# A change to a kernel

A Trainium2 kernel in raw Bass. Each change is traced through the code before it is run; then its result is given, and at the end why.

## The inputs

The reference program's inputs, by name, type and shape:

~~~text
x: float32 [3327, 128]
adj: float32 [3327, 3327]
L0_gnn_W: float32 [128, 128]
L0_gnn_b: float32 [128]
L1_gnn_Wq: float32 [1024, 128]
L1_gnn_Wk: float32 [1024, 128]
L1_gnn_Wv: float32 [1024, 128]
L1_gnn_Wo: float32 [128, 1024]
L2_gnn_W: float32 [128, 128]
L2_gnn_b: float32 [128]
L3_gnn_weight: float32 [128, 128]
L3_gnn_att_src: float32 [1, 128]
L3_gnn_att_dst: float32 [1, 128]
~~~

## The kernel

This version passes the check below. Parts that the changes do not touch are left out, as marked.

~~~python
from contextlib import ExitStack
import concourse.bass as bass
from concourse import mybir
F32 = mybir.dt.float32
F32R = mybir.dt.float32r
ALU = mybir.AluOpType
ACT = mybir.ActivationFunctionType
AX = mybir.AxisListType
P = 128
N = 3327
F = 128
BLOCKS = -(-N // P)
NP = BLOCKS * P
FULL = (BLOCKS - 1) * P
LAST = N - FULL
HALF = BLOCKS // 2
HEADS = 8
BATCHES = 128
QCOLS = HEADS * F
VG = HEADS + 1
SCALE = float(F) ** -0.5
EPS = 1e-5
BANK = 512
# ... lines 24 to 26 left out
SCORE_ROWS = KROWS + SPLITS
LOWER = P // 2
GROUPS = NP * P
VROWS = NP + 2
# ... lines 31 to 36 stand in the diff
DVE_SLOTS = 2
ADJ_PARTS = ((0, 7), (7, 13), (13, 19), (19, BLOCKS))
FINISH_AT = 9
HIGH, BOUND, ADJ_BOUND = 30.0, 40.0, 5.0
# ... lines 41 to 44 left out
class Chain:
    def __init__(self, eng, sem):
        self.eng, self.sem, self.n = eng, sem, 0
    def __call__(self, ins):
        self.n += 1
        ins.then_inc(self.sem, 1)
        self.eng.wait_ge(self.sem, self.n)
class Memory:
    def __init__(self, nc, stack):
        self.nc, self.stack, self.used = nc, stack, []
        stack.callback(self.clear)
    def clear(self):
        if self.used:
            self.nc.clear_and_free_semaphores(self.used)
            self.nc.all_engine_barrier()
    def sb(self, name, shape, dt=F32):
        return self.stack.enter_context(self.nc.sbuf_tensor(name, list(shape), dt))
    def sem(self, name):
        self.used.append(self.nc.alloc_semaphore(name))
        return self.used[-1]
    def sems(self, name, n):
        return [self.sem(f"{name}{k}") for k in range(n)]
def bcast(ap, n):
    p, a = ap.shape
    return ap.unsqueeze(2).to_broadcast([p, a, n])
def inverse_root(nc, link, root, tmp, value):
    v = nc.vector
    link(v.reciprocal(root, root))
    link(v.tensor_tensor(tmp, root, root, ALU.mult))
    link(v.tensor_tensor(tmp, tmp, value, ALU.mult))
    link(v.tensor_scalar(tmp, tmp, -0.5, 1.5, ALU.mult, ALU.add))
    link(v.tensor_tensor(root, root, tmp, ALU.mult))
def layer_norm(nc, dve, link, x, sq, norm):
    v = nc.vector
    stat, tmp, rstd = norm.stat, norm.tmp, norm.rstd
# ... lines 80 to 84 left out
    v.tensor_scalar(stat[:, :], stat[:, :], 1.0 / F, EPS, ALU.mult, ALU.add).then_inc(norm.var_ready, 1)
    dve.wait_ge(norm.root_ready, 1)
    inverse_root(nc, link, rstd[:, :], tmp[:, :], stat[:, :])
    v.tensor_tensor(x[:, :, :], x[:, :, :], bcast(rstd[:, :], F), ALU.mult).then_inc(norm.done, 1)
def layer_norm_root(nc, act, norm):
    act.wait_ge(norm.var_ready, 1)
    nc.scalar.activation(norm.rstd[:, :], norm.stat[:, :], ACT.Sqrt).then_inc(norm.root_ready, 1)
class Norm:
    def __init__(self, mem, name):
# ... lines 94 to 99 stand in the diff
        tail = mem.sb("o_tail", [VG, P])
        zeroed, ident_made, loaded = mem.sem("zeroed"), mem.sem("ident_made"), mem.sem("setup_loaded")
        block = stack.enter_context(nc.Block())
        @block.gpsimd
        def _(pool):
            nc.gpsimd.memset(keep.ident[:, :], 0.0).then_inc(ident_made, 1)
            pool.wait_ge(ident_made, 1)
            nc.gpsimd.affine_select(out=keep.ident[:, :], in_=keep.ident[:, :], compare_op=ALU.not_equal,
                                    fill=1.0, base=0, pattern=[[-1, P]],
                                    channel_multiplier=1).then_inc(ident_made, 1)
        @block.vector
        def _(dve):
            nc.vector.memset(keep.x[96:P, BLOCKS - 1, :], 0.0).then_inc(zeroed, 1)
            nc.vector.memset(tail[:, :], 1.0).then_inc(zeroed, 1)
            nc.vector.memset(keep.ones[:, :], 1.0)
        @block.sync
        def _(sp):
            sp.dma_start(keep.bias0[:, :], b0.partition_broadcast(P)).then_inc(loaded, LOAD)
            sp.dma_start(keep.bias2[:, :], b2.partition_broadcast(P)).then_inc(loaded, LOAD)
            sp.dma_start(keep.att_src[:, :], att_src[0].partition_broadcast(P)).then_inc(loaded, LOAD)
            sp.dma_start(keep.att_dst[:, :], att_dst.rearrange("a f -> f a")).then_inc(loaded, LOAD)
# ... lines 121 to 126 left out
def adjacency_phase(nc, keep, adj, adj_t):
    regular = adj[0:FULL].rearrange("(i p) m -> i p m", p=P)
    flat_t = adj_t.rearrange("i p j q -> i p (j q)")
    with ExitStack() as stack:
        mem = Memory(nc, stack)
        nat = [mem.sb(f"nat{b}", [P, NP]) for b in range(2)]
        tr = [mem.sb(f"tr{b}", [P, NP]) for b in range(2)]
        positive, floor, tmp = (mem.sb("row_" + x, [P, BLOCKS]) for x in ("positive", "floor", "tmp"))
        degrees, roots = mem.sem("degrees"), mem.sem("roots")
        loaded = mem.sems("adj_loaded", 2)
        padded, summed = mem.sem("adj_padded"), mem.sem("adj_summed")
        turned = mem.sems("half_turned", 2)
        copied = mem.sems("half_copied", 2)
        stored = mem.sems("adj_stored", 2)
        chain = mem.sem("adj_chain")
        block = stack.enter_context(nc.Block())
        @block.sync
        def _(sp):
            def load(i, b):
                sp.dma_start(nat[b][:, 0:N], regular[i]).then_inc(loaded[b], LOAD)
# ... lines 147 to 235 left out
        mem = Memory(nc, stack)
        w = mem.sb(name + "w", [P, F])
        w_t = mem.sb(name + "w_t", [P, F])
        x_t = mem.sb(name + "x_t", [P, BLOCKS, P])
        z = mem.sb(name + "z", [P, BLOCKS, F])
        tile = [mem.sb(f"{name}tile{b}", [P, BLOCKS, P]) for b in range(2)]
        tmp = [mem.sb(f"{name}tmp{b}", [P, F]) for b in range(2)]
        norm = Norm(mem, name)
        w_loaded, turned, copied = mem.sem(name + "w_loaded"), mem.sem(name + "turned"), mem.sem(name + "copied")
        projected, z_ready = mem.sem(name + "projected"), mem.sem(name + "z_ready")
        loaded, acc_ready = mem.sems(name + "loaded", 2), mem.sems(name + "acc_ready", 2)
        added, scaled, done = mem.sems(name + "added", 2), mem.sems(name + "scaled", 2), mem.sems(name + "done", 2)
        chain = mem.sem(name + "chain")
        ps = keep.ps
        w_col = NP
        acc = [ps[:, BANK * b:BANK * b + F] for b in range(2)]
        block = stack.enter_context(nc.Block())
        @block.sync
        def _(sp):
            sp.dma_start(w[:, :], weight).then_inc(w_loaded, LOAD)
            with sp.Fori(0, BLOCKS // 2) as t:
                for b in range(2):
                    sp.wait_ge(acc_ready[b], t)
                    sp.dma_start(tile[b][:, :, :].rearrange("p j q -> p (j q)"),
                                 flat_t[2 * t + b]).then_inc(loaded[b], LOAD)
# ... lines 261 to 323 left out
        def _(act):
            layer_norm_root(nc, act, norm)
def projection_phase(nc, keep, weights, parts_of, norms_of, v_ext):
    with ExitStack() as stack:
        mem = Memory(nc, stack)
        w = mem.sb("wqkv", [P, 3, HEADS, F])
        w_t = mem.sb("wqkv_t", [P, 3, HEADS, P])
        x_t = mem.sb("qkv_x_t", [P, NP])
        parts = [mem.sb(f"qk_parts{b}", [P, SPLITS, HEADS, P]) for b in range(PART_BUFS)]
        norm = [mem.sb(f"qk_norm{b}", [P, P]) for b in range(PART_BUFS)]
        square = [mem.sb(f"qk_square{b}", [P, HEADS, P]) for b in range(2)]
        v_rows = [mem.sb(f"v_rows{b}", [P, BANK, VG]) for b in range(2)]
        w_loaded, x_turned, w_turned = mem.sem("wqkv_loaded"), mem.sem("qkv_x_turned"), mem.sem("wqkv_turned")
        x_copied, w_copied, ones_set = mem.sem("qkv_x_copied"), mem.sem("wqkv_copied"), mem.sem("v_ones_set")
        projected, rounded, squared = mem.sem("qk_projected"), mem.sem("qk_rounded"), mem.sem("qk_squared")
        rested, normed = mem.sem("qk_rested"), mem.sem("qk_normed")
        stored = mem.sems("qk_stored", PART_BUFS)
        v_projected, v_copied, v_stored = mem.sem("v_projected"), mem.sem("v_copied"), mem.sems("v_stored", 2)
        ps = keep.ps
# ... lines 343 to 356 left out
        block = stack.enter_context(nc.Block())
# ... lines 358 to 442 left out
        def _(pool):
            for b in range(2):
                nc.gpsimd.memset(v_rows[b][:, :, HEADS:VG], 1.0).then_inc(ones_set, 1)
# ... lines 446 to 476 left out
        mem = Memory(nc, stack)
        nat = mem.sb("max_nat", [P, NP])
# ... lines 479 to 483 left out
        padded, loaded = mem.sem("max_padded"), mem.sems("max_loaded", 2)
# ... lines 485 to 487 left out
        ps = keep.ps
        pairs = BATCHES // 2
        blocks_of = [(j, min(4, 24 - j)) for j in range(0, 24, 4)] + [(24, 1), (25, 1)]
        block = stack.enter_context(nc.Block())
# ... lines 492 to 525 left out
        def _(pool):
            nc.gpsimd.memset(nat[:, N:NP], 0.0).then_inc(padded, 1)
        @block.scalar
        def _(act):
            act.wait_ge(padded, 1)
            with act.Fori(0, BLOCKS) as i:
                act.wait_ge(nat_loaded, (i + 1) * (3 * LOAD))
                nc.scalar.activation(nat[:, :], nat[:, :], ACT.Copy, scale=2.0 / SCALE).then_inc(nat_scaled, 1)
# ... lines 534 to 566 left out
        mem = Memory(nc, stack)
# ... lines 568 to 572 left out
        mosts, most_known, chain = mem.sem("b_mosts"), mem.sem("b_most_known"), mem.sem("b_chain")
        block = stack.enter_context(nc.Block())
        @block.sync
        def _(sp):
            sp.dma_start(k_len[:, :], k_norms[0:BATCHES * N].rearrange("(d n) -> d n", n=N)).then_inc(k_loaded, LOAD)
            sp.dma_start(q_len[:, :], q_norms[0:BATCHES * N].rearrange("(d n) -> d n", n=N)).then_inc(q_loaded, LOAD)
# ... lines 579 to 598 left out
        def _(act):
            act.wait_ge(squared, 1)
            nc.scalar.activation(q_len[:, :], q_len[:, :], ACT.Sqrt).then_inc(rooted, 1)
        @block.gpsimd
        def _(pool):
            pool.wait_ge(mosts, 2)
            nc.gpsimd.partition_all_reduce(all_most[:, :], most[:, :], P, bass.bass_isa.ReduceOp.max).then_inc(most_known, 1)
def shift_phase(nc, keep, top, q_shift):
    with ExitStack() as stack:
        mem = Memory(nc, stack)
        part = [mem.sb(f"s_part{s}", [P, NP]) for s in range(SPLITS)]
        rounded, rested, stored = mem.sem("s_rounded"), mem.sem("s_rested"), mem.sem("s_stored")
        block = stack.enter_context(nc.Block())
        @block.sync
        def _(sp):
            sp.wait_ge(rounded, 1)
            sp.dma_start(q_shift[0], part[0][:, :]).then_inc(stored, LOAD)
            sp.wait_ge(rested, 1)
            sp.dma_start(q_shift[1], part[1][:, :]).then_inc(stored, LOAD)
            sp.wait_ge(stored, SPLITS * LOAD)
        @block.vector
        def _(dve):
            v = nc.vector
            v.tensor_scalar(part[0][:, :].bitcast(F32R), top[:, :], -1.0, None, ALU.mult).then_inc(rounded, 1)
            dve.wait_ge(rounded, 1)
            v.scalar_tensor_tensor(out=part[1][:, :].bitcast(F32R), in0=top[:, :], scalar=-1.0,
                                   in1=part[0][:, :].bitcast(F32R), op0=ALU.mult, op1=ALU.subtract).then_inc(rested, 1)
def attention_phase(nc, keep, group, pool_blocks, adj_t, k_parts, q_parts, q_shift, v_ext, o_rows):
# ... lines 627 to 637 left out
    pairs = chunks * turns
# ... lines 639 to 665 left out
    half = width // 2
    tiles = [(LOWER, BANK, half), (0, 0, 0)]
    with ExitStack() as stack:
        mem = Memory(nc, stack)
        adj_c = mem.sb(name + "adj", [P, BLOCKS, width])
# ... lines 671 to 677 left out
        loaded, v_loaded, cleared = mem.sems(name + "loaded", 2), mem.sems(name + "v_loaded", 2), mem.sem(name + "cleared")
        scores_ready = mem.sems(name + "scores_ready", 2)
        factored, added, sums_exped, scores_exped, multiplied, batch_summed = (mem.sem(name + x) for x in (
            "factored", "added", "sums_exped", "scores_exped", "multiplied", "batch_summed"))
        acc_read, stored = mem.sem(name + "acc_read"), mem.sem(name + "stored")
        ps = keep.ps
        per_load = len(tiles) * (K_LOADS + Q_LOADS + 1) * LOAD
        per_store = 4 * LOAD
        acc = [ps[:, BANK * (6 + b):BANK * (6 + b) + acc_cols] for b in range(2)]
# ... lines 687 to 701 left out
        block = stack.enter_context(nc.Block())
        @block.sync
        def _(sp):
            def load(d, b, at):
                for row, _, begin in tiles:
                    cols = bass.ds(at + begin, half)
                    load_k(sp, k_tile[b], row, k_of[d], loaded[b])
                    load_q(sp, q_tile[b], row, half, q_of[d, :, cols], loaded[b])
                    sp.dma_start(q_tile[b][row + KROWS:row + SCORE_ROWS, :], shift_of[d, :, cols]
                                 ).then_inc(loaded[b], LOAD)
# ... lines 712 to 853 left out
        def _(pool):
            for b in range(2):
                nc.gpsimd.memset(k_tile[b][:, :], 1.0).then_inc(cleared, 1)
            if n_pool:
                with pool.Fori(0, chunks) as c:
                    with pool.Fori(0, turns) as t:
                        for k in range(units):
                            b, j = divmod(k, BLOCKS)
                            if by_pool[j]:
# ... lines 863 to 865 left out
                                nc.gpsimd.tensor_tensor(flat(k), flat(k), adj_c[:, j, :],
                                                        ALU.mult).then_inc(multiplied, 1)
        @block.vector
        def _(dve):
            v = nc.vector
            def finish(b, batch):
                dve.wait_ge(batch_summed, batch)
                v.tensor_copy(o_tile[b][:, :], acc[b]).then_inc(acc_read, 1)
            v.memset(ps[:, BANK * 6:], 1.0).then_inc(cleared, 1)
            dve.wait_ge(cleared, 3)
            with dve.Fori(0, chunks) as c:
                with dve.Fori(0, turns) as t:
                    for k in range(units):
# ... lines 879 to 882 left out
                        if not by_pool[j]:
                            dve.wait_ge(scores_ready[False], batch * n_dve + (dve_rank[j] + 1))
                            v.scalar_tensor_tensor(
                                out=halves(flat(k)), in0=score(j), scalar=SCALE / 2, in1=halves(adj_c[:, j, :]),
                                op0=ALU.mult, op1=ALU.add
                            ).then_inc(added, 1)
                        if j == FINISH_AT:
# ... lines 890 to 1054 stand in the diff
                pe.wait_ge(tau_ready, i + 1)
                for lo, to in ((0, 7 * BANK - NP), (7 * BANK - NP, DEN_COLS)):
                    for g in range(4):
                        ins = nc.tensor.matmul(ps[32 * g:32 * (g + 1), NP + lo:NP + to], ones[0:rows, :],
                                               tau[i % 2][0:rows, DEN_COLS * g + lo:DEN_COLS * g + to],
                                               start=begin, stop=end, skip_group_check=True)
                ins.then_inc(summed, 1)
                pe.wait_ge(both_ready, i + 1)
                for at in range(0, NP, BANK):
                    to = min(at + BANK, NP)
                    ins = nc.tensor.matmul(ps[:, at:to], h[0:rows, i, :], both[i % 2][0:rows, at:to],
                                           start=begin and to < NP, stop=end, skip_group_check=True)
# ... lines 1067 to 1075 stand in the diff
            for k in range(rest // P):
# ... lines 1077 to 1104 stand in the diff
                nc.gpsimd.memset(nat[b][:, N:NP], 1.0).then_inc(padded, 1)
            nc.gpsimd.memset(den_of[:, :], 0.0).then_inc(padded, 1)
            nc.gpsimd.memset(ones[:, :], 1.0).then_inc(padded, 1)
        @block.vector
# ... lines 1109 to 1130 stand in the diff
                b, rows = i % 2, rows_of[i]
# ... lines 1132 to 1141 stand in the diff
                v.tensor_tensor(both[b][0:rows, :], tau[b][0:rows, :], nat_i[0:rows, :], ALU.mult).then_inc(both_ready, 1)
                if i >= 1:
# ... lines 1144 to 1162 stand in the diff
        self.x = mem.sb("x", [P, BLOCKS, F])
        self.ident = mem.sb("ident", [P, P])
        self.ones = mem.sb("ones", [P, 1])
        self.bias0, self.bias2 = mem.sb("bias0", [P, F]), mem.sb("bias2", [P, F])
        self.att_src, self.att_dst = mem.sb("att_src", [P, F]), mem.sb("att_dst", [P, 1])
        self.rowsum, self.absmax = mem.sb("rowsum", [P, BLOCKS]), mem.sb("absmax", [P, BLOCKS])
        self.deg0, self.deg2 = mem.sb("deg0", [P, BLOCKS]), mem.sb("deg2", [P, BLOCKS])
def program(nc, x, adj, w0, b0, wq, wk, wv, wo, w2, b2, w3, att_src, att_dst, out):
    def scratch(name, shape, dt=F32):
        return nc.dram_tensor(name, shape, dt).ap()
    adj_t = scratch("adj_t", (BLOCKS, P, BLOCKS, P))
# ... lines 1174 to 1176 left out
    v_ext, o_rows = scratch("v_ext", (2 * P, VROWS, VG)), scratch("o_rows", (VG, GROUPS))
    with ExitStack() as stack:
        keep = Kept(Memory(nc, stack))
# ... lines 1180 to 1191 left out
            shift_phase(nc, keep, top, q_shift)
        with nc.If(bounded < 1):
            for group in reversed(CHUNK_GROUPS):
                attention_phase(nc, keep, group, (), adj_t, k_parts, q_parts, q_shift, v_ext, o_rows)
# ... lines 1196 to 1204 stand in the diff
    import numpy as np
    import concourse.bacc as bacc
    from concourse.bass_utils import run_bass_kernel_spmd
    nc = bacc.Bacc("TRN2", target_bir_lowering=False, num_devices=1)
# ... lines 1209 to 1217 left out
~~~

## The check

Each version is built for the chip and then run in the instruction-level simulator with its race detector on. The run must end, and the outputs must be finite and agree with the reference within bounds. A version can fail by a data race, a semaphore race, a deadlock, NaN or inf, wrong values, a read of memory that it has not written, or a refusal by the build. The simulator fills memory that was never written with NaN and refuses most reads of bytes that still belong to an earlier tile.

## Change 1, to the kernel above

~~~diff
--- before.py
+++ after.py
@@ -31,6 +31,9 @@
 LOAD = 16
 PART_BUFS = 4
 EDGE_LOADS = 3
+TILE_BUFS = 3
+ACC_BUFS = 3
+O_BUFS = 6
 DEN_COLS = 6 * P
 LEAK = 0.2
 CHUNK_GROUPS = ((0, 2, 7), (14, 2, 6))
@@ -94,6 +97,37 @@
         self.stat, self.tmp, self.rstd = (mem.sb(f"{name}_{x}", [P, BLOCKS]) for x in ("stat", "tmp", "rstd"))
         self.var_ready, self.root_ready, self.done = (mem.sem(f"{name}_{x}") for x in (
             "var_ready", "root_ready", "norm_done"))
+class RowNorm:
+    def __init__(self, mem, name, group):
+        self.group = group
+        self.stats, self.moments = mem.sb(name + "_stats", [P, BLOCKS, 6]), mem.sb(name + "_moments", [P, BLOCKS, 2])
+        self.var, self.rstd, self.tmp = (mem.sb(f"{name}_{x}", [P, BLOCKS]) for x in ("var", "rstd", "tmp"))
+        self.var_ready, self.root_ready, self.normed = (mem.sem(f"{name}_{x}") for x in (
+            "var_ready", "root_ready", "normed"))
+    def blocks(self, t):
+        return range(self.group * t, self.group * (t + 1))
+    def columns(self, tile, t):
+        return tile[:, self.group * t:self.group * (t + 1)]
+    def moments_of(self, nc, link, x, t):
+        v, last = nc.vector, self.blocks(t)[-1]
+        for i in self.blocks(t):
+            ins = v.bn_stats(self.stats[:, i, :], x[:, i, :])
+        link(ins)
+        for i in self.blocks(t):
+            ins = v.bn_aggr(self.moments[:, i, :], self.stats[:, i, :])
+        link(ins)
+        var = self.moments[:, self.blocks(t)[0]:last + 1, 1:2].rearrange("p i a -> p (i a)")
+        v.tensor_scalar(self.columns(self.var, t), var, EPS, None, ALU.add).then_inc(self.var_ready, 1)
+    def root(self, nc, act, t):
+        act.wait_ge(self.var_ready, t + 1)
+        nc.scalar.activation(self.columns(self.rstd, t), self.columns(self.var, t), ACT.Sqrt).then_inc(self.root_ready, 1)
+    def scale(self, nc, dve, link, x, t):
+        dve.wait_ge(self.root_ready, t + 1)
+        inverse_root(nc, link, self.columns(self.rstd, t), self.columns(self.tmp, t), self.columns(self.var, t))
+        for i in self.blocks(t):
+            ins = nc.vector.tensor_scalar(x[:, i, :], x[:, i, :], self.moments[:, i, 0:1], self.rstd[:, i:i + 1],
+                                          ALU.subtract, ALU.mult)
+        ins.then_inc(self.normed, 1)
 def setup_phase(nc, keep, x_in, b0, b2, att_src, att_dst, o_rows):
     with ExitStack() as stack:
         mem = Memory(nc, stack)
@@ -890,165 +924,334 @@
                             finish(1 - b, batch)
             dve.wait_ge(stored, (chunks * BATCHES - 2) * per_store)
             finish(1, chunks * BATCHES)
-def output_phase(nc, keep, wo, o_rows):
+class Second:
+    def __init__(self, mem):
+        self.w = mem.sb("g2w", [P, F])
+        self.z = mem.sb("g2z", [P, BLOCKS, F])
+        self.tile = [mem.sb(f"g2tile{b}", [P, BLOCKS, P]) for b in range(TILE_BUFS)]
+        self.w_loaded, self.loaded = mem.sem("g2w_loaded"), mem.sems("g2loaded", TILE_BUFS)
+    def load(self, sp, adj_t, i):
+        b = i % TILE_BUFS
+        sp.dma_start(self.tile[b][:, :, :].rearrange("p j q -> p (j q)"), adj_t[i].rearrange("p j q -> p (j q)")
+                     ).then_inc(self.loaded[b], LOAD)
+class Edge:
+    def __init__(self, mem):
+        self.w, self.w_t = mem.sb("e_w", [P, F]), mem.sb("e_w_t", [P, F])
+        self.att, self.by_dst = mem.sb("e_att", [P, P]), mem.sb("e_by_dst", [P, P])
+        self.h = mem.sb("e_h", [P, BLOCKS, F])
+        self.dst = mem.sb("e_dst", [P, NP])
+        self.src = mem.sb("e_src", [P, BLOCKS])
+        self.nat = [mem.sb(f"e_nat{b}", [P, NP]) for b in range(EDGE_LOADS)]
+        self.w_loaded, self.loaded = mem.sem("e_w_loaded"), mem.sems("e_loaded", EDGE_LOADS)
+    def load(self, sp, adj, i):
+        b = i % EDGE_LOADS
+        if i < BLOCKS - 1:
+            sp.dma_start(self.nat[b][:, 0:N], adj[P * i:P * (i + 1)]).then_inc(self.loaded[b], LOAD)
+        else:
+            sp.dma_start(self.nat[b][0:112, 0:N], adj[FULL:FULL + 112]).then_inc(self.loaded[b], LOAD)
+            sp.dma_start(self.nat[b][112:LAST, 0:N], adj[FULL + 112:N]).then_inc(self.loaded[b], LOAD)
+def output_phase(nc, keep, wo, o_rows, adj_t, w2, second):
     x = keep.x
     rows = o_rows.rearrange("h (i r c) -> i r h c", r=P, c=P)
+    pairs = BLOCKS // 2
     with ExitStack() as stack:
         mem = Memory(nc, stack)
         w = mem.sb("wo", [P, P, HEADS])
         w_t = mem.sb("wo_t", [P, HEADS, F])
-        o = [mem.sb(f"o_rows{b}", [P, VG, P]) for b in range(2)]
+        o = [mem.sb(f"o_rows{b}", [P, VG, P]) for b in range(O_BUFS)]
         inv = [mem.sb(f"o_inv{b}", [P, P]) for b in range(2)]
         o_t = [mem.sb(f"o_t{b}", [P, HEADS, P]) for b in range(2)]
-        sq = mem.sb("wo_sq", [P, BLOCKS, F])
-        norm = Norm(mem, "wo")
+        x_t = [mem.sb(f"o_x_t{b}", [P, 2 * P]) for b in range(2)]
+        norm = RowNorm(mem, "wo", 2)
         w_loaded, w_turned, w_copied = mem.sem("wo_loaded"), mem.sem("wo_turned"), mem.sem("wo_copied")
-        loaded, inverted, scaled = mem.sems("o_loaded", 2), mem.sems("o_inverted", 2), mem.sems("o_scaled", 2)
-        turned, copied = mem.sems("o_turned", 2), mem.sems("o_copied", 2)
-        projected, added = mem.sems("o_projected", 2), mem.sems("o_added", 2)
+        loaded = mem.sems("o_loaded", O_BUFS)
+        inverted, scaled, turned, copied, projected, added = (mem.sem("o_" + n) for n in (
+            "inverted", "scaled", "turned", "copied", "projected", "added"))
+        x_turned, x_copied, xw_done, z_ready = (mem.sem("o_" + n) for n in ("x_turned", "x_copied", "xw_done", "z_ready"))
         chain = mem.sem("wo_chain")
         ps = keep.ps
+        x_bank, xw_bank = ps[:, 6 * BANK:6 * BANK + 2 * P], ps[:, 7 * BANK:7 * BANK + 2 * F]
         block = stack.enter_context(nc.Block())
         @block.sync
         def _(sp):
             sp.dma_start(w[:, :, :].rearrange("p c h -> p (c h)"), wo).then_inc(w_loaded, LOAD)
-            with sp.Fori(0, BLOCKS // 2) as t:
-                for b in range(2):
-                    sp.wait_ge(turned[b], t)
-                    sp.dma_start(o[b][:, :, :], rows[2 * t + b]).then_inc(loaded[b], LOAD)
+            for i in range(BLOCKS):
+                if i >= O_BUFS:
+                    sp.wait_ge(turned, i - O_BUFS + 1)
+                sp.dma_start(o[i % O_BUFS][:, :, :], rows[i]).then_inc(loaded[i % O_BUFS], LOAD)
+                if i == O_BUFS - 1:
+                    sp.dma_start(second.w[:, :], w2).then_inc(second.w_loaded, LOAD)
+                    for b in range(TILE_BUFS):
+                        second.load(sp, adj_t, b)
         @block.tensor
         def _(pe):
+            def turn_x(t):
+                pe.wait_ge(norm.normed, t + 1)
+                if t:
+                    pe.wait_ge(x_copied, t)
+                for b in range(2):
+                    ins = nc.tensor.transpose(x_bank[:, P * b:P * (b + 1)], x[:, 2 * t + b, :], keep.ident[:, :])
+                ins.then_inc(x_turned, 1)
+            def project(t):
+                pe.wait_ge(x_copied, t + 1)
+                if t:
+                    pe.wait_ge(z_ready, t)
+                for b in range(2):
+                    ins = nc.tensor.matmul(xw_bank[:, F * b:F * (b + 1)], x_t[t % 2][:, P * b:P * (b + 1)],
+                                           second.w[:, :], start=True, stop=True)
+                ins.then_inc(xw_done, 1)
             pe.wait_ge(w_loaded, LOAD)
             for h in range(HEADS):
                 ins = nc.tensor.transpose(ps[:, P * h:P * (h + 1)], w[:, :, h], keep.ident[:, :])
             ins.then_inc(w_turned, 1)
             pe.wait_ge(w_copied, 1)
-            with pe.Fori(0, BLOCKS // 2) as t:
-                for b in range(2):
-                    pe.wait_ge(scaled[b], t + 1)
-                    pe.wait_ge(copied[b], t)
+            pe.wait_ge(second.w_loaded, LOAD)
+            for t in range(pairs):
+                for i in (2 * t, 2 * t + 1):
+                    pe.wait_ge(scaled, i + 1)
+                    if i >= 2:
+                        pe.wait_ge(copied, i - 1)
                     for h in range(HEADS):
-                        at = QCOLS * b + P * h
-                        ins = nc.tensor.transpose(ps[:, at:at + P], o[b][:, h, :], keep.ident[:, :])
-                    ins.then_inc(turned[b], 1)
-                for b in range(2):
-                    pe.wait_ge(copied[b], t + 1)
-                    pe.wait_ge(added[b], t)
-                    at = BANK * (4 + b)
+                        at = QCOLS * (i % 2) + P * h
+                        ins = nc.tensor.transpose(ps[:, at:at + P], o[i % O_BUFS][:, h, :], keep.ident[:, :])
+                    ins.then_inc(turned, 1)
+                for i in (2 * t, 2 * t + 1):
+                    pe.wait_ge(copied, i + 1)
+                    if i >= 2:
+                        pe.wait_ge(added, i - 1)
+                    at = BANK * (4 + i % 2)
                     for h in range(HEADS):
-                        ins = nc.tensor.matmul(ps[:, at:at + F], o_t[b][:, h, :], w_t[:, h, :],
+                        ins = nc.tensor.matmul(ps[:, at:at + F], o_t[i % 2][:, h, :], w_t[:, h, :],
                                                start=h == 0, stop=h == HEADS - 1)
-                    ins.then_inc(projected[b], 1)
+                    ins.then_inc(projected, 1)
+                if t >= 1:
+                    turn_x(t - 1)
+                if t >= 2:
+                    project(t - 2)
+            turn_x(pairs - 1)
+            project(pairs - 2)
+            project(pairs - 1)
         @block.scalar
         def _(act):
-            act.wait_ge(w_copied, 1)
-            with act.Fori(0, BLOCKS // 2) as t:
-                for b in range(2):
-                    act.wait_ge(turned[b], t + 1)
-                    act.wait_ge(projected[b], t)
-                    nc.scalar.activation(o_t[b][:, :, :].rearrange("p h r -> p (h r)"),
-                                         ps[:, QCOLS * b:QCOLS * (b + 1)], ACT.Copy).then_inc(copied[b], 1)
-            layer_norm_root(nc, act, norm)
+            def copy_x(t):
+                act.wait_ge(x_turned, t + 1)
+                if t >= 2:
+                    act.wait_ge(xw_done, t - 1)
+                nc.scalar.activation(x_t[t % 2][:, :], x_bank, ACT.Copy).then_inc(x_copied, 1)
+            for t in range(pairs):
+                for i in (2 * t, 2 * t + 1):
+                    act.wait_ge(turned, i + 1)
+                    if i >= 2:
+                        act.wait_ge(projected, i - 1)
+                    nc.scalar.activation(o_t[i % 2][:, :, :].rearrange("p h r -> p (h r)"),
+                                         ps[:, QCOLS * (i % 2):QCOLS * (i % 2 + 1)], ACT.Copy).then_inc(copied, 1)
+                if t >= 1:
+                    copy_x(t - 1)
+                norm.root(nc, act, t)
+            copy_x(pairs - 1)
         @block.vector
         def _(dve):
             v = nc.vector
+            link = Chain(dve, chain)
+            def divide(i):
+                row = o[i % O_BUFS]
+                dve.wait_ge(loaded[i % O_BUFS], (i // O_BUFS + 1) * LOAD)
+                v.reciprocal(inv[i % 2][:, :], row[:, HEADS, :]).then_inc(inverted, 1)
+                dve.wait_ge(inverted, i + 1)
+                v.tensor_tensor(row[:, 0:HEADS, :], row[:, 0:HEADS, :],
+                                inv[i % 2][:, :].unsqueeze(1).to_broadcast([P, HEADS, P]), ALU.mult).then_inc(scaled, 1)
+            def scale_z(t):
+                dve.wait_ge(xw_done, t + 1)
+                v.tensor_tensor(second.z[:, 2 * t:2 * t + 2, :], xw_bank.rearrange("p (i f) -> p i f", f=F),
+                                bcast(keep.deg2[:, 2 * t:2 * t + 2], F), ALU.mult).then_inc(z_ready, 1)
             dve.wait_ge(w_turned, 1)
             v.tensor_copy(w_t[:, :, :].rearrange("p h f -> p (h f)"), ps[:, 0:QCOLS]).then_inc(w_copied, 1)
-            with dve.Fori(0, BLOCKS // 2) as t:
-                for b in range(2):
-                    dve.wait_ge(loaded[b], (t + 1) * LOAD)
-                    v.reciprocal(inv[b][:, :], o[b][:, HEADS, :]).then_inc(inverted[b], 1)
-                    dve.wait_ge(inverted[b], t + 1)
-                    v.tensor_tensor(o[b][:, 0:HEADS, :], o[b][:, 0:HEADS, :],
-                                    inv[b][:, :].unsqueeze(1).to_broadcast([P, HEADS, P]),
-                                    ALU.mult).then_inc(scaled[b], 1)
-                for b in range(2):
-                    x_i = x[:, bass.ds(2 * t + b, 1), :].rearrange("p a f -> p (a f)")
-                    dve.wait_ge(projected[b], t + 1)
-                    v.tensor_tensor(x_i, ps[:, BANK * (4 + b):BANK * (4 + b) + F], x_i, ALU.add).then_inc(added[b], 1)
-            for b in range(2):
-                dve.wait_ge(added[b], BLOCKS // 2)
-            layer_norm(nc, dve, Chain(dve, chain), x, sq, norm)
-def edge_phase(nc, keep, adj, weight, out):
-    regular = adj[0:FULL].rearrange("(i p) m -> i p m", p=P)
-    x = keep.x
+            divide(0)
+            divide(1)
+            for t in range(pairs):
+                if t + 1 < pairs:
+                    divide(2 * t + 2)
+                    divide(2 * t + 3)
+                for i in (2 * t, 2 * t + 1):
+                    dve.wait_ge(projected, i + 1)
+                    at = BANK * (4 + i % 2)
+                    v.tensor_tensor(x[:, i, :], ps[:, at:at + F], x[:, i, :], ALU.add).then_inc(added, 1)
+                dve.wait_ge(added, 2 * t + 2)
+                norm.moments_of(nc, link, x, t)
+                norm.scale(nc, dve, link, x, t)
+                if t >= 2:
+                    scale_z(t - 2)
+            scale_z(pairs - 2)
+            scale_z(pairs - 1)
+def second_phase(nc, keep, adj_t, adj, w3, second, edge):
+    x, deg, bias = keep.x, keep.deg2, keep.bias2
+    pairs = BLOCKS // 2
     with ExitStack() as stack:
         mem = Memory(nc, stack)
-        w, w_t = mem.sb("e_w", [P, F]), mem.sb("e_w_t", [P, F])
-        x_t = mem.sb("e_x_t", [P, NP])
-        h = mem.sb("e_h", [P, BLOCKS, F])
-        dst = mem.sb("e_dst", [P, NP])
-        att, by_dst = mem.sb("e_att", [P, P]), mem.sb("e_by_dst", [P, P])
-        src, low_src = mem.sb("e_src", [P, BLOCKS]), mem.sb("e_low_src", [P, BLOCKS])
+        tmp = [mem.sb(f"g2tmp{b}", [P, F]) for b in range(2)]
+        x_t = [mem.sb(f"g2x_t{b}", [P, 2 * P]) for b in range(2)]
+        by_src = [mem.sb(f"g2by_src{b}", [P, 2, F]) for b in range(2)]
+        norm = RowNorm(mem, "g2", 2)
+        acc_ready, added, scaled, done = (mem.sem("g2" + n) for n in ("acc_ready", "added", "scaled", "done"))
+        att_set, w_turned, w_copied, by_dst_done, by_dst_copied = (mem.sem("g2" + n) for n in (
+            "att_set", "w_turned", "w_copied", "by_dst_done", "by_dst_copied"))
+        x_turned, x_copied, h_done, h_copied, by_src_set, src_summed = (mem.sem("g2" + n) for n in (
+            "x_turned", "x_copied", "h_done", "h_copied", "by_src_set", "src_summed"))
+        chain = mem.sem("g2chain")
+        ps = keep.ps
+        acc = [ps[:, BANK * b:BANK * b + F] for b in range(ACC_BUFS)]
+        x_bank, h_bank, dst_bank = (ps[:, BANK * b:BANK * b + 2 * P] for b in (ACC_BUFS, ACC_BUFS + 1, ACC_BUFS + 2))
+        w_bank = ps[:, BANK * 7:BANK * 7 + P]
+        block = stack.enter_context(nc.Block())
+        @block.sync
+        def _(sp):
+            sp.dma_start(edge.w[:, :], w3).then_inc(edge.w_loaded, LOAD)
+            for i in range(TILE_BUFS, BLOCKS):
+                sp.wait_ge(acc_ready, i - TILE_BUFS + 1)
+                second.load(sp, adj_t, i)
+            for b in range(EDGE_LOADS):
+                edge.load(sp, adj, b)
+        @block.tensor
+        def _(pe):
+            def turn_x(t):
+                pe.wait_ge(norm.normed, t + 1)
+                if t:
+                    pe.wait_ge(x_copied, t)
+                for b in range(2):
+                    ins = nc.tensor.transpose(x_bank[:, P * b:P * (b + 1)], x[:, 2 * t + b, :], keep.ident[:, :])
+                ins.then_inc(x_turned, 1)
+            def project(t):
+                pe.wait_ge(x_copied, t + 1)
+                if t:
+                    pe.wait_ge(h_copied, 2 * t)
+                for b in range(2):
+                    nc.tensor.matmul(h_bank[:, F * b:F * (b + 1)], x_t[t % 2][:, P * b:P * (b + 1)], edge.w_t[:, :],
+                                     start=True, stop=True)
+                nc.tensor.matmul(dst_bank, edge.by_dst[:, :], x_t[t % 2][:, :], start=True, stop=True).then_inc(h_done, 1)
+            for i in range(BLOCKS):
+                b, t = i % TILE_BUFS, i // 2
+                pe.wait_ge(second.loaded[b], (i // TILE_BUFS + 1) * LOAD)
+                if i >= ACC_BUFS:
+                    pe.wait_ge(added, i - ACC_BUFS + 1)
+                for j in range(BLOCKS):
+                    ins = nc.tensor.matmul(acc[i % ACC_BUFS], second.tile[b][:, j, :], second.z[:, j, :],
+                                           start=j == 0, stop=j == BLOCKS - 1)
+                ins.then_inc(acc_ready, 1)
+                if i == 0:
+                    pe.wait_ge(edge.w_loaded, LOAD)
+                    nc.tensor.transpose(w_bank, edge.w[:, :], keep.ident[:, :]).then_inc(w_turned, 1)
+                elif i == 1:
+                    pe.wait_ge(att_set, 1)
+                    pe.wait_ge(w_copied, 1)
+                    nc.tensor.matmul(w_bank, edge.w[:, :], edge.att[:, :], start=True, stop=True).then_inc(by_dst_done, 1)
+                elif i == 3:
+                    pe.wait_ge(by_dst_copied, 1)
+                if i % 2 and t >= 1:
+                    turn_x(t - 1)
+                if i % 2 and t >= 2:
+                    project(t - 2)
+            project(pairs - 2)
+            turn_x(pairs - 1)
+            project(pairs - 1)
+        @block.scalar
+        def _(act):
+            def copy_x(t):
+                act.wait_ge(x_turned, t + 1)
+                if t >= 2:
+                    act.wait_ge(h_done, t - 1)
+                nc.scalar.activation(x_t[t % 2][:, :], x_bank, ACT.Copy).then_inc(x_copied, 1)
+            def copy_h(t):
+                act.wait_ge(h_done, t + 1)
+                nc.scalar.activation(edge.h[:, 2 * t:2 * t + 2, :].rearrange("p i f -> p (i f)"), h_bank, ACT.Copy
+                                     ).then_inc(h_copied, 1)
+                nc.scalar.activation(edge.dst[:, 2 * P * t:2 * P * (t + 1)], dst_bank, ACT.Copy).then_inc(h_copied, 1)
+            for t in range(pairs):
+                if t >= 1:
+                    copy_x(t - 1)
+                if t >= 2:
+                    copy_h(t - 2)
+                norm.root(nc, act, t)
+            copy_h(pairs - 2)
+            copy_x(pairs - 1)
+            copy_h(pairs - 1)
+        @block.vector
+        def _(dve):
+            v = nc.vector
+            link = Chain(dve, chain)
+            def sum_src(t):
+                dve.wait_ge(h_copied, 2 * t + 2)
+                v.tensor_tensor(by_src[t % 2][:, :, :], edge.h[:, 2 * t:2 * t + 2, :],
+                                keep.att_src[:, :].unsqueeze(1).to_broadcast([P, 2, F]), ALU.mult).then_inc(by_src_set, 1)
+                dve.wait_ge(by_src_set, t + 1)
+                v.reduce_sum(edge.src[:, 2 * t:2 * t + 2], by_src[t % 2][:, :, :], AX.X).then_inc(src_summed, 1)
+            v.tensor_copy(edge.att[:, :], keep.att_dst[:, :].to_broadcast([P, P])).then_inc(att_set, 1)
+            for i in range(BLOCKS):
+                b, t = i % 2, i // 2
+                dve.wait_ge(acc_ready, i + 1)
+                v.tensor_tensor(tmp[b][:, :], acc[i % ACC_BUFS], second.z[:, i, :], ALU.add).then_inc(added, 1)
+                dve.wait_ge(added, i + 1)
+                v.scalar_tensor_tensor(out=tmp[b][:, :], in0=tmp[b][:, :], scalar=deg[:, i:i + 1], in1=bias[:, :],
+                                       op0=ALU.mult, op1=ALU.add).then_inc(scaled, 1)
+                dve.wait_ge(scaled, i + 1)
+                v.scalar_tensor_tensor(out=x[:, i, :], in0=tmp[b][:, :], scalar=0.0, in1=x[:, i, :],
+                                       op0=ALU.max, op1=ALU.add).then_inc(done, 1)
+                if i == 0:
+                    dve.wait_ge(w_turned, 1)
+                    v.tensor_copy(edge.w_t[:, :], w_bank).then_inc(w_copied, 1)
+                if b == 0:
+                    continue
+                dve.wait_ge(done, i + 1)
+                norm.moments_of(nc, link, x, t)
+                norm.scale(nc, dve, link, x, t)
+                if t == 0:
+                    dve.wait_ge(by_dst_done, 1)
+                    v.tensor_copy(edge.by_dst[:, :], w_bank).then_inc(by_dst_copied, 1)
+                if t >= 3:
+                    sum_src(t - 3)
+            for t in range(pairs - 3, pairs):
+                sum_src(t)
+def edge_phase(nc, keep, adj, out, edge):
+    x, h, dst, src, nat = keep.x, edge.h, edge.dst, edge.src, edge.nat
+    with ExitStack() as stack:
+        mem = Memory(nc, stack)
+        low_src = mem.sb("e_low_src", [P, BLOCKS])
         ones = mem.sb("e_ones", [P, 32])
-        nat = [mem.sb(f"e_nat{b}", [P, NP]) for b in range(EDGE_LOADS)]
-        edge = [mem.sb(f"e_edge{b}", [P, NP]) for b in range(2)]
+        edges = [mem.sb(f"e_edge{b}", [P, NP]) for b in range(2)]
         tau = [mem.sb(f"e_tau{b}", [P, NP]) for b in range(2)]
         both = [mem.sb(f"e_both{b}", [P, NP]) for b in range(2)]
-        sq = both[0][:, :].rearrange("p (i f) -> p i f", f=F)
-        z_t = edge[0]
+        z_t = edges[0]
         rest = NP - 4 * DEN_COLS
         den_of = mem.sb("e_den_of", [P, rest])
         den_rows = mem.sb("e_den_rows", [P, DEN_COLS])
         den = mem.sb("e_den", [P, BLOCKS])
-        norm = Norm(mem, "e")
-        w_loaded, x_turned, w_turned, x_copied, w_copied = (mem.sem("e_" + s) for s in (
-            "w_loaded", "x_turned", "w_turned", "x_copied", "w_copied"))
-        att_set, by_dst_done, h_done, h_copied, dst_done, dst_copied = (mem.sem("e_" + s) for s in (
-            "att_set", "by_dst_done", "h_done", "h_copied", "dst_done", "dst_copied"))
+        norm = RowNorm(mem, "e", BLOCKS // 2)
         padded, chain, src_ready = mem.sem("e_padded"), mem.sem("e_chain"), mem.sem("e_src_ready")
-        loaded = mem.sems("e_loaded", EDGE_LOADS)
         cut, exped, tau_ready, both_ready, rest_added = (mem.sem("e_" + s) for s in (
             "cut", "exped", "tau_ready", "both_ready", "rest_added"))
         summed, weighed = mem.sem("e_summed"), mem.sem("e_weighed")
-        z_copied, z_turned, den_copied, den_turned = (mem.sem("e_" + s) for s in (
-            "z_copied", "z_turned", "den_copied", "den_turned"))
+        z_copied, z_turned, den_copied, den_turned, den_read, joined = (mem.sem("e_" + s) for s in (
+            "z_copied", "z_turned", "den_copied", "den_turned", "den_read", "joined"))
         out_stored = mem.sem("e_out_stored")
         ps = keep.ps
-        w_ps = by_dst_ps = ps[:, 7 * BANK:7 * BANK + P]
         half = 4 * BANK
         rows_of = [P] * (BLOCKS - 1) + [LAST]
         block = stack.enter_context(nc.Block())
         @block.sync
         def _(sp):
-            sp.dma_start(w[:, :], weight).then_inc(w_loaded, LOAD)
-            for i in range(BLOCKS):
-                b = i % EDGE_LOADS
-                if i >= EDGE_LOADS:
-                    sp.wait_ge(both_ready, i - EDGE_LOADS + 1)
-                if i < BLOCKS - 1:
-                    sp.dma_start(nat[b][:, 0:N], regular[i]).then_inc(loaded[b], LOAD)
-                else:
-                    sp.dma_start(nat[b][0:112, 0:N], adj[FULL:FULL + 112]).then_inc(loaded[b], LOAD)
-                    sp.dma_start(nat[b][112:LAST, 0:N], adj[FULL + 112:N]).then_inc(loaded[b], LOAD)
-            sp.wait_ge(norm.done, 1)
-            sp.dma_start(out[0:FULL].rearrange("(i p) f -> p i f", p=P), x[:, 0:BLOCKS - 1, :]
+            for i in range(EDGE_LOADS, BLOCKS):
+                sp.wait_ge(both_ready, i - EDGE_LOADS + 1)
+                edge.load(sp, adj, i)
+            mid = BLOCKS // 2
+            sp.wait_ge(norm.normed, 1)
+            sp.dma_start(out[0:P * mid].rearrange("(i p) f -> p i f", p=P), x[:, 0:mid, :]).then_inc(out_stored, LOAD)
+            sp.wait_ge(norm.normed, 2)
+            sp.dma_start(out[P * mid:FULL].rearrange("(i p) f -> p i f", p=P), x[:, mid:BLOCKS - 1, :]
                          ).then_inc(out_stored, LOAD)
             sp.dma_start(out[FULL:FULL + 112], x[0:112, BLOCKS - 1, :]).then_inc(out_stored, LOAD)
             sp.dma_start(out[FULL + 112:N], x[112:LAST, BLOCKS - 1, :]).then_inc(out_stored, LOAD)
-            sp.wait_ge(out_stored, 3 * LOAD)
+            sp.wait_ge(out_stored, 4 * LOAD)
         @block.tensor
         def _(pe):
-            for i in range(BLOCKS):
-                ins = nc.tensor.transpose(ps[:, P * i:P * (i + 1)], x[:, i, :], keep.ident[:, :])
-            ins.then_inc(x_turned, 1)
-            pe.wait_ge(w_loaded, LOAD)
-            nc.tensor.transpose(w_ps, w[:, :], keep.ident[:, :]).then_inc(w_turned, 1)
-            pe.wait_ge(att_set, 1)
-            pe.wait_ge(w_copied, 1)
-            nc.tensor.matmul(by_dst_ps, w[:, :], att[:, :], start=True, stop=True).then_inc(by_dst_done, 1)
-            pe.wait_ge(x_copied, 2)
-            for i in range(BLOCKS):
-                ins = nc.tensor.matmul(ps[:, P * i:P * (i + 1)], x_t[:, P * i:P * (i + 1)], w_t[:, :],
-                                       start=True, stop=True)
-            ins.then_inc(h_done, 1)
-            pe.wait_ge(w_copied, 2)
-            pe.wait_ge(h_copied, 2)
-            for at in range(0, NP, BANK):
-                end = min(at + BANK, NP)
-                ins = nc.tensor.matmul(ps[:, at:end], by_dst[:, :], x_t[:, at:end], start=True, stop=True)
-            ins.then_inc(dst_done, 1)
-            pe.wait_ge(dst_copied, 1)
             pe.wait_ge(padded, EDGE_LOADS + 2)
             for i in range(BLOCKS):
                 rows, begin, end = rows_of[i], i == 0, i == BLOCKS - 1
@@ -1067,9 +1270,6 @@
                 ins.then_inc(weighed, 1)
             pe.wait_ge(z_copied, 2)
             pe.wait_ge(den_copied, 1)
-            for i in range(BLOCKS):
-                ins = nc.tensor.transpose(ps[:, P * i:P * (i + 1)], z_t[:, P * i:P * (i + 1)], keep.ident[:, :])
-            ins.then_inc(z_turned, 1)
             for k in range(DEN_COLS // P):
                 nc.tensor.transpose(ps[:, NP + P * k:NP + P * (k + 1)], den_rows[:, P * k:P * (k + 1)], keep.ident[:, :])
             pe.wait_ge(rest_added, BLOCKS)
@@ -1077,28 +1277,26 @@
                 ins = nc.tensor.matmul(ps[:, NP + k + 1:NP + k + 2], den_of[:, P * k:P * (k + 1)], keep.ones[:, :],
                                        start=True, stop=True)
             ins.then_inc(den_turned, 1)
+            for i in range(BLOCKS):
+                if i == 24:
+                    pe.wait_ge(den_read, 2)
+                nc.tensor.transpose(ps[:, P * i:P * (i + 1)], z_t[:, P * i:P * (i + 1)], keep.ident[:, :]
+                                    ).then_inc(z_turned, 1)
         @block.scalar
         def _(act):
             a = nc.scalar
-            act.wait_ge(x_turned, 1)
-            a.activation(x_t[:, 0:half], ps[:, 0:half], ACT.Copy).then_inc(x_copied, 1)
-            act.wait_ge(h_done, 1)
-            flat_h = h[:, :, :].rearrange("p i f -> p (i f)")
-            a.activation(flat_h[:, 0:half], ps[:, 0:half], ACT.Copy).then_inc(h_copied, 1)
-            act.wait_ge(dst_done, 1)
-            a.activation(dst[:, :], ps[:, 0:NP], ACT.Copy).then_inc(dst_copied, 1)
-            act.wait_ge(dst_copied, 1)
             act.wait_ge(src_ready, 1)
             for i in range(BLOCKS):
                 if i >= 2:
                     act.wait_ge(tau_ready, i - 1)
-                a.activation(edge[i % 2][:, :], dst[:, :], ACT.Relu, bias=src[:, i:i + 1]).then_inc(cut, 1)
+                a.activation(edges[i % 2][:, :], dst[:, :], ACT.Relu, bias=src[:, i:i + 1]).then_inc(cut, 1)
                 act.wait_ge(cut, i + 1)
-                a.activation(edge[i % 2][:, :], edge[i % 2][:, :], ACT.Exp, bias=low_src[:, i:i + 1],
+                a.activation(edges[i % 2][:, :], edges[i % 2][:, :], ACT.Exp, bias=low_src[:, i:i + 1],
                              scale=1.0 - LEAK).then_inc(exped, 1)
             act.wait_ge(weighed, BLOCKS)
             a.activation(z_t[:, 0:half], ps[:, 0:half], ACT.Copy).then_inc(z_copied, 1)
-            layer_norm_root(nc, act, norm)
+            for t in range(2):
+                norm.root(nc, act, t)
         @block.gpsimd
         def _(pool):
             for b in range(EDGE_LOADS):
@@ -1109,22 +1307,7 @@
         def _(dve):
             v = nc.vector
             link = Chain(dve, chain)
-            v.tensor_copy(att[:, :], keep.att_dst[:, :].to_broadcast([P, P])).then_inc(att_set, 1)
-            dve.wait_ge(x_turned, 1)
-            v.tensor_copy(x_t[:, half:NP], ps[:, half:NP]).then_inc(x_copied, 1)
-            dve.wait_ge(w_turned, 1)
-            v.tensor_copy(w_t[:, :], w_ps).then_inc(w_copied, 1)
-            dve.wait_ge(by_dst_done, 1)
-            v.tensor_copy(by_dst[:, :], by_dst_ps).then_inc(w_copied, 1)
-            dve.wait_ge(h_done, 1)
-            flat_h = h[:, :, :].rearrange("p i f -> p (i f)")
-            v.tensor_copy(flat_h[:, half:NP], ps[:, half:NP]).then_inc(h_copied, 1)
-            dve.wait_ge(h_copied, 2)
-            link(v.tensor_tensor(sq, h[:, :, :], keep.att_src[:, :].unsqueeze(1).to_broadcast([P, BLOCKS, F]),
-                                 ALU.mult))
-            link(v.reduce_sum(src[:, :], sq, AX.X))
             v.tensor_scalar(low_src[:, :], src[:, :], LEAK, None, ALU.mult).then_inc(src_ready, 1)
-            dve.wait_ge(src_ready, 1)
             dve.wait_ge(padded, EDGE_LOADS + 2)
             loads = [0] * EDGE_LOADS
             for i in range(BLOCKS):
@@ -1132,10 +1315,10 @@
                 nat_i = nat[i % EDGE_LOADS]
                 loads[i % EDGE_LOADS] += LOAD * (1 + (i == BLOCKS - 1))
                 dve.wait_ge(exped, i + 1)
-                dve.wait_ge(loaded[i % EDGE_LOADS], loads[i % EDGE_LOADS])
+                dve.wait_ge(edge.loaded[i % EDGE_LOADS], loads[i % EDGE_LOADS])
                 if i >= 2:
                     dve.wait_ge(summed, i - 1)
-                v.tensor_tensor(tau[b][0:rows, :], edge[b][0:rows, :], nat_i[0:rows, :], ALU.mult).then_inc(tau_ready, 1)
+                v.tensor_tensor(tau[b][0:rows, :], edges[b][0:rows, :], nat_i[0:rows, :], ALU.mult).then_inc(tau_ready, 1)
                 dve.wait_ge(tau_ready, i + 1)
                 if i >= 2:
                     dve.wait_ge(weighed, i - 1)
@@ -1144,19 +1327,25 @@
                     dve.wait_ge(rest_added, i)
                 v.tensor_tensor(den_of[0:rows, :], den_of[0:rows, :], tau[b][0:rows, 4 * DEN_COLS:NP], ALU.add
                                 ).then_inc(rest_added, 1)
+            dve.wait_ge(summed, BLOCKS)
+            v.tensor_copy(den_rows[:, :], ps[:, NP:8 * BANK]).then_inc(den_copied, 1)
             dve.wait_ge(weighed, BLOCKS)
-            dve.wait_ge(summed, BLOCKS)
             v.tensor_copy(z_t[:, half:NP], ps[:, half:NP]).then_inc(z_copied, 1)
-            v.tensor_copy(den_rows[:, :], ps[:, NP:8 * BANK]).then_inc(den_copied, 1)
             dve.wait_ge(den_turned, 1)
             turned = ps[:, NP:8 * BANK].rearrange("p (k c) -> p c k", c=P)[:, 0:P:32, :]
-            link(v.reciprocal(den[:, 0:4 * DEN_COLS // P].rearrange("p (g k) -> p g k", g=4), turned))
-            link(v.reciprocal(den[:, 4 * DEN_COLS // P:BLOCKS], ps[:, NP + 1:NP + 1 + rest // P]))
-            dve.wait_ge(z_turned, 1)
-            z = ps[:, 0:NP].rearrange("p (i f) -> p i f", f=F)
-            link(v.tensor_tensor(sq, z, bcast(den[:, :], F), ALU.mult))
-            link(v.tensor_tensor(x[:, :, :], sq, x[:, :, :], ALU.add))
-            layer_norm(nc, dve, link, x, sq, norm)
+            v.reciprocal(den[:, 0:4 * DEN_COLS // P].rearrange("p (g k) -> p g k", g=4), turned).then_inc(den_read, 1)
+            v.reciprocal(den[:, 4 * DEN_COLS // P:BLOCKS], ps[:, NP + 1:NP + 1 + rest // P]).then_inc(den_read, 1)
+            dve.wait_ge(den_read, 2)
+            for t in range(2):
+                dve.wait_ge(z_turned, min(-(-(norm.blocks(t)[-1] + 1) // 4) * 4, BLOCKS))
+                for i in norm.blocks(t):
+                    v.scalar_tensor_tensor(out=x[:, i, :], in0=ps[:, P * i:P * (i + 1)], scalar=den[:, i:i + 1],
+                                           in1=x[:, i, :], op0=ALU.mult, op1=ALU.add).then_inc(joined, 1)
+                dve.wait_ge(joined, norm.blocks(t)[-1] + 1)
+                norm.moments_of(nc, link, x, t)
+                if t:
+                    norm.scale(nc, dve, link, x, 0)
+            norm.scale(nc, dve, link, x, 1)
 class Kept:
     def __init__(self, mem):
         self.ps = mem.stack.enter_context(mem.nc.psum_tensor("ps", [P, 8 * BANK], F32))
@@ -1196,9 +1385,13 @@
         with nc.Else():
             for group in reversed(CHUNK_GROUPS):
                 attention_phase(nc, keep, group, POOL_BLOCKS, adj_t, k_parts, q_parts, q_shift, v_ext, o_rows)
-        output_phase(nc, keep, wo, o_rows)
-        gcn_phase(nc, keep, adj_t, w2, keep.deg2, keep.bias2, False)
-        edge_phase(nc, keep, adj, w3, out)
+        with ExitStack() as tail:
+            edge = Edge(Memory(nc, tail))
+            with ExitStack() as layer:
+                second = Second(Memory(nc, layer))
+                output_phase(nc, keep, wo, o_rows, adj_t, w2, second)
+                second_phase(nc, keep, adj_t, adj, w3, second, edge)
+            edge_phase(nc, keep, adj, out, edge)
 INPUTS = ("x", "adj", "L0_gnn_W", "L0_gnn_b", "L1_gnn_Wq", "L1_gnn_Wk", "L1_gnn_Wv", "L1_gnn_Wo", "L2_gnn_W",
           "L2_gnn_b", "L3_gnn_weight", "L3_gnn_att_src", "L3_gnn_att_dst")
 def kernel(**inputs):
~~~

### Trace

1. Hunks in order.
 - Constants: `TILE_BUFS = 3`, `ACC_BUFS = 3`, `O_BUFS = 6`.
 - `RowNorm`: per-block `bn_stats`/`bn_aggr`, with semaphores `var_ready`, `root_ready`, `normed`.
 - `Second` and `Edge`: tiles and load semaphores that outlive one phase.
 - `output_phase`: unrolled, six `o` slots, banks 6 and 7 for the second layer's projection.
 - `second_phase`: replaces the `gcn_phase` call; banks 0-2 `acc`, 3 `x_bank`, 4 `h_bank`, 5 `dst_bank`, 7 `w_bank`.
 - `edge_phase`: projections removed, denominator copy moved, z transposes moved last, norm in two halves.
 - `program`: nested `tail` and `layer` stacks.

2. Space. `Kept` prints about 15.8 KB per partition. `Edge` is 3 × 13312 (nat) + 13312 (h) + 13312 (dst) + about 2152 = 68.7 KB. `Second` is 4 × 13312 + 512 = 53.8 KB. `output_phase` has 27648 for `o`, 8192 for `w` and `w_t`, 8192 for `o_t`, and about 4.2 KB more, so 48.2 KB. The total is near 186.5 KB against the roughly 208 KiB the Trainium skill's SBUF page calls usable. `edge_phase` is smaller, near 170 KB.

3. `RowNorm`. Each block gives `bn_stats` 128 columns and six outputs, then `bn_aggr` gives two: `moments[:, i, 0:1]` is the mean and column 1 the variance. Is the statistic read too early? `link(ins)` on the last instruction of each group waits before the next group, and the Vector queue is strict FIFO. `var` reaches ScalarE through `var_ready`. `inverse_root` links every step, so `rstd` is complete before the two [P, 1] scalars are read; both are fp32. This closes.

4. `output_phase`, `o` slots. SP loads 0 to 5 freely. Load 6 waits `turned` ≥ 1, which follows PE's reads of slot 0; load 25 waits 20. `divide(6)` waits `loaded[0]` ≥ 32, and that second load can start only after the first was consumed, so no two loads share a count. `second.w` is loaded after load 5 and PE waits on it.

5. `output_phase`, cycle and banks. At t = 0, PE transposes 0 and 1, projects them, and DVE adds and normalises; ACT runs `norm.root(0)` with no `copy_x`. At t = 5, PE projects 10 and 11, then `turn_x(4)` needs `normed` ≥ 5 from DVE's trip 4, and `project(3)` needs `x_copied` ≥ 4 (ACT trip 4) and `z_ready` ≥ 3 (`scale_z(2)`, DVE trip 4). ACT's `copy_x(4)` needs `x_turned` ≥ 5 and `xw_done` ≥ 4 … more exactly `xw_done` ≥ t − 1 = 3, from PE trip 4. Only then does `root(5)` run, which DVE awaits. Every wait points at work not blocked behind it. At the end `turn_x(12)`, `project(11)` and `project(12)` match `copy_x(12)`, `scale_z(11)` and `scale_z(12)`. Bank 6 is rewritten after `x_copied`, bank 7 after `z_ready`, banks 4-5 after `added`.

6. `second_phase`. Tile load 3 waits `acc_ready` ≥ 1, after PE finished slot 0; `loaded[b]` is awaited at 16 × (i // 3 + 1). `acc[3 % 3]` is rewritten after `added` ≥ 1. `w_bank`: transpose after i = 0, DVE copy (`w_copied`), matmul after i = 1, DVE copy after its trip 1, and PE waits `by_dst_copied` at i = 3, before `project(0)` at i = 5. This closes.

7. `second_phase`, cycle. At i = 11, t = 5: PE's `turn_x(4)` needs `normed` ≥ 5 (DVE i = 9), and `project(3)` needs `x_copied` ≥ 4 and `h_copied` ≥ 6, both from ACT trip 4. ACT trip 5 runs `copy_x(4)`, `copy_h(3)`, then `root(5)`. DVE's `sum_src(2)` needs `h_copied` ≥ 6, already due. The tail order PE `project(11)`, `turn_x(12)`, `project(12)` meets ACT `copy_h(11)`, `copy_x(12)`, `copy_h(12)`. DVE covers `sum_src` 0-9 inside and 10-12 after. No cycle.

8. `Edge` across phases. `edge.load` 0 to 2 fills columns 0:N in `second_phase`; the `nat` padding columns N:NP are set by GpSimd in `edge_phase` and awaited through `padded`. These bytes are disjoint. `edge.loaded` lives in `tail`, so its counts carry over, and `loads` starts at zero with 16 per load. `src`, `h` and `dst` are all written in `second_phase`, with a block end between.

9. `edge_phase`, the moved copy. DVE now runs `dve.wait_ge(summed, BLOCKS)`, then `v.tensor_copy(den_rows[:, :], ps[:, NP:8 * BANK])`, and only afterwards `dve.wait_ge(weighed, BLOCKS)`. NP = 3328 and bank 6 is columns 3072 to 3583, so the copy reads the upper half of bank 6 and all of bank 7. Is PE done with bank 6 by then? For i = 25 PE issues the sums, `ins.then_inc(summed, 1)`, then `pe.wait_ge(both_ready, i + 1)` and the `h` matmuls over `range(0, NP, BANK)`. The last has `at` = 3072, `to` = 3328: it writes bank 6, all 128 partitions.

10. Does any other wait order them? `both_ready` 26 comes from DVE before the copy, so it releases the matmuls rather than holding them. `rest_added` and `summed` 26 both come before the last matmul. DVE has seen `weighed` only up to 24 inside the loop (`i - 1` at i = 25). PE's wait on `den_copied` stands after the loop. So the bank-6 write and the bank-6 read are unordered. The bytes are disjoint (3072-3327 against 3328-3583), yet the Trainium skill's PSUM page says any two engines on one bank and quadrant collide even at disjoint columns, and asks for guarding by bank. Before the change `weighed` was awaited first, which closed this.

11. Rest of `edge_phase`. The z transposes write banks 0-5 while DVE reads `turned` from banks 6-7; block 24 starts at 3072 and waits `den_read` ≥ 2. `z_turned` is awaited at 16 for blocks 0-12 and at 26 for the rest, so DVE reads banks 0-3 whole. The two norm halves use `var_ready` 1 and 2, matching ACT's two `root` calls. SP stores each half after `normed` 1 and 2, with four stores awaited. All closes, and by whole banks.

12. Weighing. Buffers, counts, cycles and values close. The one unordered pair is the `den_rows` copy against the last `weighed` matmul in bank 6. PE has six other matmuls first, so the two may not overlap in time, and a byte-only detector would let it pass. A bank-granular detector that asks for an order would report it. The forecast is a data race by PSUM bank conflict in `edge_phase`.

Verdict before the run: it fails with a data race (chance of passing: 35 in 100).

### Result

The version failed with a data race.

~~~text
PsumBankConflict: PSUM bank conflict (core 0): PE WRITE(ps) and the earlier DVE READ(ps) both use PSUM bank 6, partitions 0-31, and nothing orders them: the earlier instruction is DVE instruction #10583 and engine PE is only synchronized with DVE instructions through #10581.
Prior Instruction I-16390 : DVE TensorCopy wait:S[e_summed]>=26 out=[dt.float32@e_den_rows_set:[[768, 128], [1, 768]]] in=[dt.float32@ps_set+3328:[[4096, 128], [1, 768]]]  update:S[e_den_copied]++1
Current Instruction I-15999 :  PE Matmult out=[dt.float32@ps_set+3072:[[4096, 128], [1, 256]]] in=[dt.float32@e_both1_set+3072:[[3328, 127], [1, 256]], dt.float32@e_h_set+3200:[[3328, 127], [1, 128]]] start_tensor_calc=False stop_tensor_calc=True tile_size=(128, 128) tile_position=(0, 0)  update:S[e_weighed]++1
~~~

## Trying a fix

Steps 9 and 10 found this fault. The copy I-16390 reads `ps` from column 3328 after only `e_summed` >= 26, while matmul I-15999 writes 3072 to 3327, also bank 6. The repair tried here makes the copy wait for `weighed` at BLOCKS, whose last increment that matmul carries.

~~~diff
--- before.py
+++ after.py
@@ -1329,6 +1329,6 @@
                                 ).then_inc(rest_added, 1)
             dve.wait_ge(summed, BLOCKS)
+            dve.wait_ge(weighed, BLOCKS)
             v.tensor_copy(den_rows[:, :], ps[:, NP:8 * BANK]).then_inc(den_copied, 1)
-            dve.wait_ge(weighed, BLOCKS)
             v.tensor_copy(z_t[:, half:NP], ps[:, half:NP]).then_inc(z_copied, 1)
             dve.wait_ge(den_turned, 1)
~~~

With `weighed` at 26 awaited first, PE has left bank 6 before DVE reads it, and PE writes there again only after `den_copied` and `z_copied`. The wait adds no cycle: the last matmuls need `both_ready` 26, which DVE gives inside its loop. Counts and space stay the same. The remaining risk is a second fault in the new tail, but `den_read` guards block 24 and the `z_turned` counts end on whole banks, so a pass is likely. Chance of passing: 90 in 100.

The patched version passed the check.

The run confirms that this order was all the check lacked; the patched version was not run on a chip. The patch cures the fault and gives up one part of the change, the copy's overlap with the last `h` matmuls. Bank 7 alone could still be copied after `summed`. The forecast's "the `z_turned` counts end on whole banks" is false for 26: block 25 ends at 3327, inside bank 6, but PE writes no z block after it.

## Why change 1 failed

The deciding rule is in the Trainium skill's PSUM page: accesses by two engines are kept apart by bank and quadrant, not by address. Before the change, DVE's wait for `weighed` at `BLOCKS` stood ahead of the copy. On a chip an actual overlap raises `PSUM_COLLISION` and mostly gives the reader wrong data. Nothing forbids that overlap in the failing version; whether it occurs is not run.

The trace in hindsight. Steps 9 and 10 decided it. One statement is false. Step 10 says that `rest_added` 26 comes before the last matmul, but that matmul waits on `both_ready`, and PE waits on `rest_added` only after its loop, so nothing orders the two; the step's conclusion stands. Step 5 corrects its own "`xw_done` ≥ 4" to 3, which is right: the third increment is `project(2)`, which PE issues in trip 4. The result settles step 12's doubt: between two engines in PSUM the detector works by bank and quadrant, not bytes. The patched version's pass supports the other steps in the simulator only.

To carry over. When a PSUM read is moved ahead of a wait, work out which banks and quadrants it touches and check that every other engine's last earlier access to the same bank and quadrant, at any columns, is still ordered before it.
